# A change to a kernel

A Trainium2 kernel in raw Bass. Each change is traced through the code before it is run; then its result is given, and at the end why.

## The inputs

From the reference program:

~~~python
kernel_name = 'mk_cond_seq_d2_seqx_r2_607cf9'
~~~

The reference program's inputs, by name, type and shape:

~~~text
x: float32 [4, 1024, 512]
cond_256: float32 [4, 128]
L0_cond_norm_w: float32 [512, 128]
L0_cond_up_w: float32 [4096, 512]
L0_cond_down_w: float32 [512, 2048]
L1_cond_Wd: float32 [128, 512]
L1_cond_bd: float32 [128]
L1_cond_Wu: float32 [512, 128]
L1_cond_bu: float32 [512]
L1_cond_Wdd: float32 [65536, 128]
L1_cond_bdd: float32 [65536]
L1_cond_Wdu: float32 [65536, 128]
L1_cond_bdu: float32 [65536]
~~~

## The kernel

This version passes the check below. Parts that the changes do not touch are left out, as marked.

~~~python
from contextlib import ExitStack
import concourse.bass as bass
from concourse import mybir
F32 = mybir.dt.float32
F16 = mybir.dt.float16
BF16 = mybir.dt.bfloat16
F8 = mybir.dt.float8e4
I32 = mybir.dt.int32
ALU = mybir.AluOpType
ACT = mybir.ActivationFunctionType
AX = mybir.AxisListType
P = 128
ROUND = 1.5 * 2.0 ** 23
# ... lines 14 to 19 stand in the diff
    C = cond.shape[1]
    FF = down_w.shape[1]
    BN = Wd.shape[0]
    N = NB * L
    CH = 512
    NCH = N // CH
    TT = CH // P
    KD = D // P
    FT = FF // P
    HB = C // 32
    GROUPS = 16
    UNITS, NAT, NATT = 128, 3, 5
    assert C == P and BN == P and D == CH and L == 2 * CH and NB == 4 and FT == 16 and TT == 4 and KD == 4
    xt = x.rearrange("b l d -> (b l) d")
    ot = out.rearrange("b l d -> (b l) d")
    x1_dram = nc.dram_tensor("x1_scratch", (N, D), F32, kind="Internal").ap()
    delta_dram = nc.dram_tensor("delta_scratch", (GROUPS, P, 512), F32, kind="Internal").ap()
    delta_of = delta_dram.rearrange("g (t q b) (y k m) -> y b (g t) k q m", t=4, q=8, b=NB, y=2, k=2)
    def rows(ap, c):
        return ap[bass.ds(c * CH, CH), :].rearrange("(t p) d -> p t d", p=P)
    with ExitStack() as ctx:
        def sb(name, shape, dt):
            return ctx.enter_context(nc.sbuf_tensor(name, shape, dt))
        def sem(name):
            return ctx.enter_context(nc.semaphore(name))
        w_hi_reg = sb("w_hi", [P, KD * FF], F32)
        w_lo_reg = sb("w_lo", [P, KD * FF], F32)
        w_hi = w_hi_reg[:, :].bitcast(F16).rearrange("p (k f) -> p k f", k=KD)
        w_lo = w_lo_reg[:, :].bitcast(F16).rearrange("p (k f) -> p k f", k=KD)
        wqT = sb("wqT", [P, FT, D], F8)
        base_wd = sb("base_wd", [P, KD * BN], F32)
        base_wu = sb("base_wu", [P, D], F32)
# ... lines 52 to 56 left out
        xh = x_halves[:, :, 0]
        xl = x_halves[:, :, 1]
        xn = sb("xn", [P, TT, D], F32)
        xn_lo = xn[:, :, :].bitcast(F16)[:, :, 0:D]
        xn_hi = sb("xn_hi", [P, TT, D], F16)
        sc_row = sb("sc_row", [P, D], F32)
        xr = sb("xr", [P, 2, D], F32)
# ... lines 64 to 70 left out
        bu_bc = sb("bu_bc", [P, D], F32)
        identf = sb("identf", [P, P], F32)
        identb = sb("identb", [P, P], BF16)
        ones = sb("ones", [P, P], F32)
        cond_rows = sb("cond_rows", [NB, C], F32)
        condT = sb("condT", [P, NB], F32)
        cond4 = sb("cond4", [P, HB, NB], F32)
        cond_diag = sb("cond_diag", [P, HB, 32], F32)
        sc = sb("sc", [P, KD, NB], F32)
        sc_now = sb("sc_now", [P, KD], F32)
        sc_abs = sb("sc_abs", [P, KD, NB], F32)
        absmax = sb("absmax", [P, 1], F32)
        allmax = sb("allmax", [P, 1], F32)
        max_diag = sb("max_diag", [1, 1], F32)
# ... lines 85 to 91 stand in the diff
        winv = sb("winv", [P, 2 * FT], F32)
        ss = sb("ss", [P, TT], F32)
        rstd = sb("rstd", [P, TT], F32)
        mhalf = sb("mhalf", [P, TT], F32)
# ... lines 96 to 104 left out
        bank = [ctx.enter_context(nc.psum_tensor(f"bank{i}", [P, 512], F32)) for i in range(8)]
        GATE, VAL = [bank[0], bank[1]], [bank[2], bank[3]]
        Y, HY, TA, TB = bank[4:8]
        def upn(jj, i):
            o = (jj % 3) * 1024 + i * 512
            return qreg[:, o:o + 512]
# ... lines 111 to 115 left out
        def down_rows(dt):
            o = (4, 8, 12, 8)[dt]
            return h[:, o:o + 4, :].rearrange("p a b -> p (a b)")
        base = [s_bc[:, :], xr[:, 0, :], piece(0), piece(1)]
# ... lines 120 to 126 stand in the diff
        down_T = w_lo_reg[:, 0:2 * CH].rearrange("p (a t) -> p a t", a=2)
        delta_d = delta_reg[:, 0:2, :].rearrange("p s e -> p (s e)").rearrange("p (b d) -> p b d", b=NB)
        delta_u = delta_reg[:, 2:4, :].rearrange("p s e -> p (s e)").rearrange("p (k b n) -> p k b n", k=KD, b=NB)
        wd_all = delta_reg[:, 4:6, :].rearrange("p s e -> p (s e)").rearrange("p (b c) -> p b c", b=NB)
        wu_all = delta_reg[:, 6:8, :].rearrange("p s e -> p (s e)").rearrange("p (b d) -> p b d", b=NB)
        x1_bank = [GATE[0], VAL[0], GATE[1], VAL[1]]
        up_bank = [HY, TB, Y, TB]
        down_bank = [TA, HY] + [TA] * (NCH - 2)
        cond_rep = xr[0:NB, 0, :]
        ident_ready, consts_ready = sem("ident_ready"), sem("consts_ready")
        small_in, base_in, cond_in = sem("small_in"), sem("base_in"), sem("cond_in")
        setup_pe, setup_act, setup_dve = (sem(n) for n in ("setup_pe", "setup_act", "setup_dve"))
        max_turned, max_found, max_spread = sem("max_turned"), sem("max_found"), sem("max_spread")
# ... lines 140 to 146 stand in the diff
        piece_in = [sem(f"piece_in{i}") for i in range(2)]
        piece_biased, piece_quant, mean_step, base_done = (sem(n) for n in (
# ... lines 149 to 154 stand in the diff
            "gate_full", "val_full", "gelu_done", "h_done", "abs_done", "max_done"))
        absrun_turned, max_read, scale_step, s_turned, s_bc_done = (sem(n) for n in (
            "absrun_turned", "max_read", "scale_step", "s_turned", "s_bc_done"))
        h_scaled, q_done = sem("h_scaled"), sem("q_done")
        nat_turned, delta_mm, stage_full, stage_free = (sem(n) for n in (
            "nat_turned", "delta_mm", "stage_full", "stage_free"))
        delta_back, delta_turned, layers_ready = (sem(n) for n in ("delta_back", "delta_turned", "layers_ready"))
        xr_in = [sem(f"xr_in{i}") for i in range(2)]
        xr_last = [sem(f"xr_last{t}") for t in range(TT)]
        x1_out = [sem(f"x1_out{i}") for i in range(2)]
        y_full, y_done = sem("y_full"), sem("y_done")
        bu_in, bd_in = sem("bu_in"), sem("bd_in")
        x1_in = [sem(f"x1_in{i}") for i in range(2)]
        x1_turned, x1T_done = sem("x1_turned"), sem("x1T_done")
        round_added, q_done_act = sem("round_added"), sem("q_done_act")
        x1_biased, down_full, relu_done, up_full, up_done = (sem(n) for n in (
            "x1_biased", "down_full", "relu_done", "up_full", "up_done"))
        out_done = [sem(f"out_done{i}") for i in range(2)]
# ... lines 173 to 212 left out
        def _(sp):
            def load_x(c):
                if c == 1:
                    sp.wait_ge(ta_full, KD)
                else:
                    sp.wait_ge(x_turned, 32 * TT * (c - 1))
                sp.dma_start(xn[:, :, :], rows(xt, c)).then_inc(x_in, 16)
            def turn_x(n, t):
                cols = slice(t * P, (t + 1) * P)
                sp.wait_ge(x_hi_done, KD + TT * (n - 1) + t + 1)
                sp.dma_start(xh[:, n % 2, :, cols], xn_hi[:, t, :], transpose=True).then_inc(x_turned, 16)
                sp.wait_ge(x_lo_done, TT * (n - 1) + t + 1)
                sp.dma_start(xl[:, n % 2, :, cols], xn_lo[:, t, :], transpose=True).then_inc(x_turned, 16)
            def load_up(jj):
                if jj >= 3:
                    sp.wait_ge(w_turned, 2 * (jj - 2))
                for i in range(2):
                    r = (jj + FT * i) * P
# ... lines 231 to 324 left out
            for t in range(TT):
                sp.dma_start(xn[:, t, :], xt[t * P:(t + 1) * P, :]).then_inc(x0_in[t], 16)
# ... lines 327 to 332 left out
            sp.dma_start(base[1], bdd.rearrange("(n d) -> n d", d=D)).then_inc(base_in, 16)
# ... lines 334 to 342 left out
            sp.dma_start(bu_bc[:, :], bu.rearrange("(a d) -> a d", a=1).to_broadcast([P, D])).then_inc(bu_in, 16)
# ... lines 344 to 364 left out
            for par in range(2):
                sp.wait_ge(out_done[par], 16 * (NCH // 2 + (TT - 1) * par))
        @block.gpsimd
        def _(pool):
            pool.memset(identf[:, :], 0.0).then_inc(ident_ready, 1)
            pool.memset(identb[:, :], 0.0).then_inc(ident_ready, 1)
            pool.wait_ge(ident_ready, 2)
            for m in (identf, identb):
                pool.affine_select(out=m[:, :], in_=m[:, :], compare_op=ALU.not_equal, fill=1.0, base=0,
                                   pattern=[[-1, P]], channel_multiplier=1).then_inc(ident_ready, 1)
            pool.memset(stage[:, :], 0.0).then_inc(stage_free, 16)
            pool.memset(ones[:, :], 1.0).then_inc(consts_ready, 1)
            pool.memset(mhalf[:, :], -0.5).then_inc(consts_ready, 1)
# ... lines 378 to 389 stand in the diff
            for c in range(NCH):
                par = c % 2
                pool.wait_ge(x1_turned, KD * (c + 1))
                if c >= 2:
                    pool.wait_ge(out_done[par], 16 * (c // 2))
                for t in range(TT):
                    pool.tensor_tensor(out_buf[:, par, t, :], x1_buf[par][:, t, :], bu_bc[:, :],
                                       ALU.add).then_inc(x1_biased, 1)
        @block.scalar
        def _(act):
            def square_x(n, par, t):
                if is_first(n):
# ... lines 402 to 408 stand in the diff
                    act.wait_ge(sc_copied, 1)
# ... lines 410 to 423 stand in the diff
                for i in range(2):
                    m = 2 * jj + i
# ... lines 426 to 434 stand in the diff
            def copy_pieces(i):
                dt, f0 = i // 2, 8 * (i % 2)
                act.wait_ge(ta_full, TA_PIECE + i + 1)
                act.activation(wqT[:, f0:f0 + 8, dt * P:(dt + 1) * P],
                               TA[:, :].bitcast(BF16).rearrange("p (f d) -> p f d", f=8), ACT.Copy, saturate=False).then_inc(ta_freed, 1)
            def round_pair(c, k0):
                for k in (k0, k0 + 1):
                    act.wait_ge(h_scaled, FT * c + k + 1)
                    act.activation(h[:, k, :], h[:, k, :], ACT.Copy, bias=ROUND).then_inc(round_added, 1)
                for k in (k0, k0 + 1):
                    act.wait_ge(round_added, FT * c + k + 1)
                    act.activation(q[:, k, :], h[:, k, :], ACT.Copy, bias=-ROUND).then_inc(q_done, 1)
            def copy_scales(c):
                act.wait_ge(s_turned, c + 1)
                act.activation(s_bc[:, :], TB[:, :], ACT.Copy).then_inc(s_bc_done, 1)
            def read_sums(m):
                act.wait_ge(delta_mm, m + 2)
                act.wait_ge(stage_free, 16 * (m // 2 + 1))
                act.activation(stage[:, :], HY[:, :], ACT.Copy).then_inc(stage_full, 1)
            def run(c, par, b):
                first, last = is_first(c), b is None
                for j in range(FT):
# ... lines 457 to 463 stand in the diff
                                   scale=desc[:, 2 * j + 1:2 * j + 2]).then_inc(gelu_done, 1)
                    if first and j + 2 < FT:
                        w_hi_half(j + 2)
# ... lines 467 to 474 left out
                    if not last:
                        for t in squares_in(c, j):
                            square_x(c + 1, 1 - par, t)
# ... lines 478 to 481 left out
                    if first and 7 <= j < 15:
                        for p in (2 * (j - 7), 2 * (j - 7) + 1):
# ... lines 484 to 486 left out
                            act.activation(piece(p), piece(p), ACT.Copy, scale=wtot[:, 2:3], bias=ROUND).then_inc(piece_biased, 1)
                    if first and j >= 8:
                        copy_pieces(j - 8)
                    if first and j < 6:
                        for m in {4: (4, 5), 5: (6, 7)}.get(j, (j,)):
                            act.wait_ge(rows_in[m // 2], 16)
                            half = down_rows(m // 2)[:, FF // 2 * (m % 2):FF // 2 * (m % 2 + 1)]
                            act.activation(half, half, ACT.Abs, accum_out=wabs[:, m:m + 1]).then_inc(rows_summed, 1)
                    for m in batch_at(c, j):
                        if m % 2 == 1:
                            read_sums(m)
            act.wait_ge(ident_ready, 3)
# ... lines 499 to 511 stand in the diff
            def copy_x1(c, par, slices=range(KD)):
                if not (c < 2) and 0 in slices:
                    act.wait_ge(down_full, c - 1)
                for k in slices:
                    act.wait_ge(x1_turned, KD * c + k + 1)
                    act.activation(x1T[:, par, k, :], x1_bank[k][:, :], ACT.Copy).then_inc(x1T_done, 1)
            def relu_down(c, par):
# ... lines 519 to 521 left out
                act.activation(down_T[:, par, :], down_bank[c][:, :], ACT.Relu, bias=bdc[:, 0:1]).then_inc(relu_done, 1)
            def round_tiles(m0, m1):
                for m in range(m0, m1):
                    k = 2 * m + 1
                    act.wait_ge(h_scaled, FT * (NCH - 1) + k + 1)
                    act.activation(h[:, k, :], h[:, k, :], ACT.Copy, bias=ROUND).then_inc(round_added, 1)
                    act.wait_ge(round_added, FT * (NCH - 1) + m + 1)
                    act.activation(q[:, k, :], h[:, k, :], ACT.Copy, bias=-ROUND).then_inc(q_done_act, 1)
# ... lines 530 to 543 left out
                    copy_x1(c + 1, (c + 1) % 2)
        @block.vector
        def _(dve):
# ... lines 547 to 578 stand in the diff
                    dve.wait_ge(sc_copied, 1)
                dve.wait_ge(x_hi_done, k + 1)
                dve.scalar_tensor_tensor(xl[:, 0, k, :], x_bank(k)[:, :], sc_now[:, k:k + 1], xh[:, 0, k, :],
# ... lines 582 to 588 stand in the diff
            def x_lower(n, t):
                dve.wait_ge(x_hi_done, KD + TT * (n - 1) + t + 1)
                dve.tensor_tensor(xn_lo[:, t, :], xn[:, t, :], xn_hi[:, t, :], ALU.subtract).then_inc(x_lo_done, 1)
            def finish_max(c):
# ... lines 593 to 599 left out
                dve.tensor_scalar(s4[:, :], rs[:, :], 127.0, None, ALU.mult).then_inc(scale_step, 1)
                dve.tensor_scalar(fy[:, :], mc[:, :], wtot[:, 3:4], None, ALU.mult).then_inc(scale_step, 1)
            def quantise(c, k0):
                if k0 == 0:
                    dve.wait_ge(s_bc_done, c + 1)
                for k in (k0, k0 + 1):
                    dve.tensor_tensor(h[:, k, :], h[:, k, :], s_bc[:, :], ALU.mult).then_inc(h_scaled, 1)
            def quant_pieces(i):
# ... lines 608 to 610 left out
                if i > 0:
                    dve.wait_ge(ta_full, TA_PIECE + i)
# ... lines 613 to 631 left out
            def layer_of_batch(b):
                dve.wait_ge(delta_turned, 2 * b + 1)
                dve.scalar_tensor_tensor(wd_all[:, b, :], HY[:, :], DELTA_SCALE, base_wd[:, :],
                                         ALU.mult, ALU.add).then_inc(layers_ready, 1)
                dve.wait_ge(delta_turned, 2 * b + 2)
                dve.scalar_tensor_tensor(wu_all[:, b, :], TB[:, :], DELTA_SCALE, base_wu[:, :],
                                         ALU.mult, ALU.add).then_inc(layers_ready, 1)
            def residual(c, t, bank):
# ... lines 640 to 646 left out
                dve.scalar_tensor_tensor(rows, bank[:, :], fy[:, t:t + 1], rows,
                                         ALU.mult, ALU.add).then_inc(y_done, 1)
# ... lines 649 to 651 left out
            def run(c, par, b):
                first, last = is_first(c), b is None
                for j in range(FT):
# ... lines 655 to 662 left out
                    if not first and 10 <= j < 10 + TT:
                        residual(c - 1, j - 10, Y)
                    if j > 0:
# ... lines 666 to 672 stand in the diff
                        dve.tensor_copy(base_wd[:, :], TA[:, :]).then_inc(ta_freed, 1)
                    if first and j == 3:
                        dve.wait_ge(ta_full, TA_BASE + 2)
                        dve.tensor_copy(base_wu[:, :], TA[:, :]).then_inc(ta_freed, 1)
                    if first and j == 7:
                        dve.wait_ge(ta_full, TA_MEAN + 1)
                        dve.tensor_scalar(wtot[:, 1:2], TA[:, 0:1], 1.0 / (D * FF), 1e-5, ALU.mult,
                                          ALU.max).then_inc(ta_freed, 1)
                        dve.wait_ge(ta_freed, TA_MEAN + 1)
                        dve.reciprocal(wtot[:, 2:3], wtot[:, 1:2]).then_inc(mean_step, 1)
                        dve.tensor_scalar(wtot[:, 3:4], wtot[:, 1:2], 1.0 / 127.0, None, ALU.mult).then_inc(mean_step, 1)
# ... lines 684 to 698 stand in the diff
                    if first and j == 0:
                        dve.wait_ge(base_in, 64)
                        for i in (0, 2):
                            dve.scalar_tensor_tensor(base[i], base[i + 1], DELTA_SCALE, base[i], ALU.mult, ALU.add).then_inc(base_done, 1)
# ... lines 703 to 707 left out
                    if not last:
                        if j == mean_slot(c):
                            mean_square(c + 1)
# ... lines 711 to 715 left out
            dve.tensor_copy(cond_rep.rearrange("b (a r c) -> b a r c", a=HB, r=4),
                            cond_rows[:, :].rearrange("b (a c) -> b a c", a=HB).unsqueeze(2).to_broadcast([NB, HB, 4, 32])
                            ).then_inc(cond_spread, 1)
# ... lines 719 to 728 stand in the diff
            dve.wait_ge(setup_dve, 1)
# ... lines 730 to 772 stand in the diff
                    dve.wait_ge(up_full, TT * c + t + 1)
                    dve.wait_ge(x1_biased, TT * c + t + 1)
                    o = out_buf[:, par, t, :]
                    dve.tensor_tensor(o, up_bank[t][:, :], o, ALU.add).then_inc(up_done, 1)
            def quantise_last(k0):
                c = NCH - 1
                for k in (k0, k0 + 1):
                    dve.tensor_tensor(h[:, k, :], h[:, k, :], s_bc[:, :], ALU.mult).then_inc(h_scaled, 1)
                dve.wait_ge(h_scaled, FT * c + k0 + 1)
                dve.tensor_scalar(q[:, k0, :], h[:, k0, :], ROUND, ROUND, ALU.add, ALU.subtract).then_inc(q_done, 1)
# ... lines 783 to 790 left out
            residual(NCH - 1, 3, x1_bank[3])
            add_up(1, 1)
            for c in range(2, NCH):
# ... lines 794 to 807 stand in the diff
                        mm = pe.transpose(w_bank(jj)[i][:, k * P:(k + 1) * P], upn(jj, i)[:, k * P:(k + 1) * P], identf[:, :])
                    mm.then_inc(w_turned, 1)
            def spread_row(b):
                pe.wait_ge(ta_freed, ta_row(b))
                for k in range(KD):
                    mm = pe.transpose(TA[:, k * P:(k + 1) * P], sc[:, k, b:b + 1].to_broadcast([P, P]), identf[:, :])
                mm.then_inc(ta_full, 1)
            def turn_pieces(i):
                pe.wait_ge(piece_quant, 4 * i + 4)
                pe.wait_ge(ta_freed, TA_PIECE + i)
                for p in (2 * i, 2 * i + 1):
                    for a in range(4):
# ... lines 820 to 834 stand in the diff
                    pe.wait_ge(stage_full, m // 2 + 1)
                cols = slice(256 * (m % 2), 256 * (m % 2) + 256)
                for a in range(HB):
                    for t in range(4):
                        mm = pe.matmul(HY[32 * t:32 * t + 32, cols], cond_diag[:, a, :], natT[:, (4 * m + t) % NATT, :, a, :],
                                       start=(a == 0), stop=(a == HB - 1))
                mm.then_inc(delta_mm, 1)
            def turn_deltas(b):
                if b == 0:
                    pe.wait_ge(delta_back, 16 * NB * (2 + KD))
# ... lines 845 to 848 left out
                for k in range(KD):
                    mm = pe.transpose(HY[:, k * P:(k + 1) * P], delta_d[:, b, k * P:(k + 1) * P], identf[:, :])
                mm.then_inc(delta_turned, 1)
                if b > 0:
                    pe.wait_ge(layers_ready, 2 * b)
                for k in range(KD):
                    mm = pe.transpose(TB[:, k * P:(k + 1) * P], delta_u[:, k, b, :], identf[:, :])
                mm.then_inc(delta_turned, 1)
            def turn_absrun(c):
                pe.wait_ge(max_done, FT * (c + 1))
                if c == NCH - 1:
                    pe.wait_ge(layers_ready, 2 * NB)
                for t in range(TT):
                    mm = pe.transpose(TB[:, t * P:(t + 1) * P], absrun[:, t * P:(t + 1) * P], identf[:, :])
                mm.then_inc(absrun_turned, 1)
            def spread_scales(c):
                pe.wait_ge(scale_step, 4 * c + 3)
                for t in range(TT):
                    mm = pe.transpose(TB[:, t * P:(t + 1) * P], s4[:, t:t + 1].to_broadcast([P, P]), identf[:, :])
                mm.then_inc(s_turned, 1)
            def down_products(c, t):
                if t == 0:
                    pe.wait_ge(ta_freed, TA0)
# ... lines 872 to 874 left out
                for f in range(FT):
                    mm = pe.matmul(Y[:, :], q[:, f, t * P:(t + 1) * P], wqT[:, f, :], start=(f == 0), stop=(f == FT - 1))
                mm.then_inc(y_full, 1)
            def last_down_products():
                for f in range(FT):
# ... lines 880 to 883 left out
                    for t in range(TT):
                        mm = pe.matmul(x1_bank[t][:, :], q[:, f, t * P:(t + 1) * P], wqT[:, f, :], start=(f == 0), stop=(f == FT - 1))
                        if f == FT - 1:
                            mm.then_inc(y_full, 1)
            def run(c, par, b):
                first, last = is_first(c), b is None
                if not first:
                    pe.wait_ge(x_turned, 32 * TT * c)
# ... lines 892 to 902 stand in the diff
                        delta_products(m)
                    if last and 10 <= j < 14:
                        turn_deltas(j - 10)
                    if first and j in (2, 3):
                        if j == 2:
                            pe.wait_ge(base_done, 2)
                        pe.wait_ge(ta_freed, TA_BASE + j - 2)
# ... lines 910 to 917 stand in the diff
                        pe.wait_ge(mean_step, 1)
                        pe.wait_ge(ta_freed, TA_MEAN)
                        pe.matmul(TA[:, 0:1], ones[:, :], wtot[:, 0:1], start=True, stop=True).then_inc(ta_full, 1)
                    if not (first and j < 2):
                        pe.wait_ge(h_done, n - 1)
                    up_products(par, j, VAL[j % 2], val_full)
                    if not first and j == 0:
                        spread_scales(c - 1)
                    if row_in(c, j):
                        spread_row(b)
                    if first and j >= 8:
# ... lines 929 to 945 stand in the diff
            mm.then_inc(setup_pe, 1)
            keep_busy(6)
            pe.wait_ge(setup_act, 1)
            pe.wait_ge(cond_copied, 2)
# ... lines 950 to 970 stand in the diff
                    pe.wait_ge(x1_in[par], 16 * (b + 1))
                for k in slices:
                    if c == 2:
# ... lines 974 to 978 left out
                    for t in range(TT):
                        mm = pe.transpose(x1_bank[k][:, t * P:(t + 1) * P], x1_buf[par][:, t, k * P:(k + 1) * P], identf[:, :])
                    mm.then_inc(x1_turned, 1)
            def down_layer(c, b, par):
# ... lines 983 to 986 left out
                for k in range(KD):
                    mm = pe.matmul(down_bank[c][:, :], wd_all[:, b, k * BN:(k + 1) * BN], x1T[:, par, k, :], start=(k == 0), stop=(k == KD - 1))
                mm.then_inc(down_full, 1)
            def up_layer(c, b, par):
                pe.wait_ge(relu_done, c + 1)
                for t in range(TT):
# ... lines 993 to 998 left out
                    pe.matmul(up_bank[t][:, :], down_T[:, par, t * P:(t + 1) * P],
# ... lines 1000 to 1036 left out
~~~

## The check

Each version is built for the chip and then run in the instruction-level simulator with its race detector on. The run must end, and the outputs must be finite and agree with the reference within bounds. A version can fail by a data race, a semaphore race, a deadlock, NaN or inf, wrong values, a read of memory that it has not written, or a refusal by the build. The simulator fills memory that was never written with NaN and refuses most reads of bytes that still belong to an earlier tile.

## Change 1, to the kernel above

~~~diff
--- before.py
+++ after.py
@@ -14,6 +14,8 @@
 DELTA_SCALE = 0.1
 EPS = 1e-6
 X_BITS = 9
+EXPONENT = 0x7F800000
+ONE_EXPONENT = 2.0 ** 23
 W_BITS = 14
 def conditioned_block(nc, x, cond, norm_w, up_w, down_w, Wd, bd, Wu, bu, Wdd, bdd, Wdu, bdu, out):
     NB, L, D = x.shape
@@ -85,7 +87,6 @@
         max_row = sb("max_row", [1, 1], F32)
         pow2 = sb("pow2", [P, 1], F32)
         inv2 = sb("inv2", [P, 1], F32)
-        exps = sb("exps", [P, 1], I32)
         desc = sb("desc", [P, 2 * FT], F32)
         wss = sb("wss", [P, 2 * FT], F32)
         wexp = sb("wexp", [P, 2 * FT], I32)
@@ -120,7 +121,7 @@
         def w_bank(jj):
             return (GATE[1], VAL[1]) if jj == 1 else (Y, TB)
         def x_bank(k):
-            return (GATE[0], TA, VAL[0], HY)[k]
+            return (GATE[1], TA, VAL[0], HY)[k]
         x1_buf = [xn, x_split[:, 0, :].rearrange("p (t d) -> p t d", t=TT)]
         x1T = w_hi_reg[:, 0:2 * KD * CH].rearrange("p (a k t) -> p a k t", a=2, k=KD)
         out_buf = w_hi_reg[:, 2 * KD * CH:].rearrange("p (a t d) -> p a t d", a=2, t=TT)
@@ -140,7 +141,7 @@
         desc_done, cond_spread, cond_turned, cond_copied, cond_ready, sc_copied = (sem(n) for n in ("desc_done", "cond_spread", "cond_turned", "cond_copied", "cond_ready", "sc_copied"))
         nat_in = [sem(f"nat_in{t}") for t in range(NAT)]
         upn_in = [sem(f"upn_in{i}") for i in range(3)]
-        w_squared, w_expd, w_scaled, w_turned = sem("w_squared"), sem("w_expd"), sem("w_scaled"), sem("w_turned")
+        w_squared, w_expd, w_scaled, w1_scaled, w_turned = sem("w_squared"), sem("w_expd"), sem("w_scaled"), sem("w1_scaled"), sem("w_turned")
         w_hi_done, w_lo_done = sem("w_hi_done"), sem("w_lo_done")
         rows_in = [sem(f"rows_in{i}") for i in range(4)]
         rows_summed = sem("rows_summed")
@@ -149,6 +150,7 @@
             "piece_biased", "piece_quant", "mean_step", "base_done"))
         x0_in = [sem(f"x0_in{t}") for t in range(TT)]
         x_in, x_squared, ms_done, x_rstd, x_scaled = sem("x_in"), sem("x_squared"), sem("ms_done"), sem("x_rstd"), sem("x_scaled")
+        x2_squared, x2_scaled = sem("x2_squared"), sem("x2_scaled")
         ta_full, ta_freed, x_hi_done, x_lo_done, x_turned = (sem(n) for n in (
             "ta_full", "ta_freed", "x_hi_done", "x_lo_done", "x_turned"))
         gate_full, val_full, gelu_done, h_done, abs_done, max_done = (sem(n) for n in (
@@ -378,12 +380,15 @@
             pool.memset(cond_diag[:, :, :], 0.0).then_inc(consts_ready, 1)
             pool.wait_ge(consts_ready, 3)
             def norm_x(n):
-                pool.wait_ge(ms_done, n + 1)
+                pool.wait_ge(ms_done, n + 2)
                 pool.tensor_tensor(rstd[:, :], ss[:, :], mhalf[:, :], ALU.pow).then_inc(x_rstd, 1)
             def run(c, par, b):
                 if b is not None:
                     norm_x(c + 1)
-            norm_x(0)
+            for i in range(2):
+                two = slice(2 * i, 2 * i + 2)
+                pool.wait_ge(ms_done, i + 1)
+                pool.tensor_tensor(rstd[:, two], ss[:, two], mhalf[:, two], ALU.pow).then_inc(x_rstd, 1)
             chunks(run)
             pool.wait_ge(bu_in, 16)
             pool.wait_ge(h_scaled, FT * NCH)
@@ -402,7 +407,7 @@
                     act.wait_ge(x0_in[t], 16)
                 elif t == 0:
                     act.wait_ge(x_in, 16 * n)
-                    act.wait_ge(x_rstd, n)
+                    act.wait_ge(x_rstd, n + 1)
                 act.activation(xl[:, par, t, :].bitcast(BF16), xn[:, t, :], ACT.Square, accum_out=ss[:, t:t + 1]).then_inc(x_squared, 1)
             def x_hi_first(k):
                 if k == 0:
@@ -410,14 +415,14 @@
                 act.wait_ge(ta_full, k + 1)
                 act.activation(xh[:, 0, k, :], x_bank(k)[:, :], ACT.Copy, scale=sc_now[:, k:k + 1]).then_inc(x_hi_done, 1)
             def x_high(n, t):
-                act.wait_ge(x_scaled, TT * n + t + 1)
+                act.wait_ge(x_scaled, TT * n + t)
                 if t == 0 and n > 1:
                     act.wait_ge(x_turned, 32 * TT * (n - 1))
                 act.activation(xn_hi[:, t, :], xn[:, t, :], ACT.Copy).then_inc(x_hi_done, 1)
             def copy_row(b):
                 act.wait_ge(ta_full, ta_row(b) + 1)
                 if b > 0:
-                    act.wait_ge(x_scaled, TT * 2 * b)
+                    act.wait_ge(x_scaled, TT * 2 * b - 1)
                 act.activation(sc_row[:, :], TA[:, :], ACT.Copy).then_inc(ta_freed, 1)
             def w_square(jj):
                 act.wait_ge(upn_in[jj % 3], 32 * (jj // 3 + 1))
@@ -426,9 +431,10 @@
                     if m > 0:
                         act.wait_ge(w_squared, m)
                     act.activation(xr[:, 1, :], upn(jj, i), ACT.Square, accum_out=wss[:, m:m + 1]).then_inc(w_squared, 1)
-            def w_hi_half(jj):
-                for i in range(2):
-                    m, ft = 2 * jj + i, jj + FT * i
+            def w_hi_half(jj, halves=range(2)):
+                for p in halves:
+                    i = 1 - p
+                    m, ft = 2 * jj + p, jj + FT * i
                     act.wait_ge(w_turned, m + 1)
                     act.activation(w_hi[:, :, ft * P:(ft + 1) * P],
                                    w_bank(jj)[i][:, :].rearrange("p (k f) -> p k f", k=KD), ACT.Copy).then_inc(w_hi_done, 1)
@@ -457,7 +463,7 @@
                     n = FT * c + j
                     act.wait_ge(gate_full, n + 1)
                     if first:
-                        act.wait_ge(desc_done, max(1, j - 1))
+                        act.wait_ge(desc_done, max(1, j))
                     if not (first and j < 2):
                         act.wait_ge(max_done, n - 1)
                     act.activation(g[:, j % 2, :], GATE[j % 2][:, :], ACT.Gelu,
@@ -499,13 +505,20 @@
             act.activation(unused[:, :], identf[:, 0:1], ACT.Gelu).then_inc(stage_full, 1)
             act.wait_ge(setup_pe, 1)
             act.activation(g[:, 1, :], GATE[0][:, :], ACT.Copy).then_inc(setup_act, 1)
-            for t in range(TT - 2):
+            for t in (0, 1, 3):
                 square_x(0, 0, t)
             w_square(0)
+            act.wait_ge(x_rstd, 2)
+            act.activation(xn[:, 2, :], xn[:, 2, :], ACT.Copy, scale=rstd[:, 2:3]).then_inc(x2_scaled, 1)
             w_square(1)
-            w_hi_half(0)
-            for k in range(KD):
+            x_hi_first(0)
+            w_hi_half(0, (0,))
+            for k in range(1, KD):
                 x_hi_first(k)
+            w_hi_half(0, (1,))
+            for i in (1, 0):
+                act.wait_ge(w_expd, 6)
+                act.activation(upn(1, i), upn(1, i), ACT.Copy, scale=winv[:, 2 + i:3 + i]).then_inc(w1_scaled, 1)
             w_square(2)
             w_hi_half(1)
             chunks(run)
@@ -547,32 +560,30 @@
             def w_exponents(jj):
                 a, b = 2 * jj, 2 * jj + 2
                 dve.wait_ge(w_squared, 2 * jj + 2)
-                dve.tensor_scalar(wexp[:, a:b], wss[:, a:b].bitcast(I32), 24, None,
-                                  ALU.logical_shift_right).then_inc(w_expd, 1)
-                dve.wait_ge(w_expd, 5 * jj + 1)
-                dve.tensor_scalar(winv[:, a:b].bitcast(I32), wexp[:, a:b], -1.0, 190.0 + W_BITS,
+                dve.tensor_scalar(wexp[:, a:b], wss[:, a:b].bitcast(I32), 24, 23,
+                                  ALU.logical_shift_right, ALU.logical_shift_left).then_inc(w_expd, 1)
+                dve.wait_ge(w_expd, 3 * jj + 1)
+                dve.tensor_scalar(winv[:, a:b].bitcast(I32), wexp[:, a:b], -1.0, (190.0 + W_BITS) * ONE_EXPONENT,
                                   ALU.mult, ALU.add).then_inc(w_expd, 1)
-                dve.tensor_scalar(desc[:, a:b].bitcast(I32), wexp[:, a:b], 1.0, 64.0 - W_BITS,
+                dve.tensor_scalar(desc[:, a:b].bitcast(I32), wexp[:, a:b], 1.0, (64.0 - W_BITS) * ONE_EXPONENT,
                                   ALU.mult, ALU.add).then_inc(w_expd, 1)
-                dve.wait_ge(w_expd, 5 * jj + 3)
-                dve.tensor_scalar(winv[:, a:b].bitcast(I32), winv[:, a:b].bitcast(I32), 23, None,
-                                  ALU.logical_shift_left).then_inc(w_expd, 1)
-                dve.tensor_scalar(desc[:, a:b].bitcast(I32), desc[:, a:b].bitcast(I32), 23, None,
-                                  ALU.logical_shift_left).then_inc(w_expd, 1)
-                dve.wait_ge(w_expd, 5 * jj + 5)
-            def w_scale(jj):
-                for i in range(2):
+                dve.wait_ge(w_expd, 3 * jj + 3)
+            def w_scale(jj, halves=range(2)):
+                for i in (1 - p for p in halves):
                     m = 2 * jj + i
                     dve.tensor_scalar(upn(jj, i), upn(jj, i), winv[:, m:m + 1], None, ALU.mult).then_inc(w_scaled, 1)
-            def w_lo_half(jj):
-                for i in range(2):
-                    m, ft = 2 * jj + i, jj + FT * i
+            def scale_descales(a, b):
+                dve.tensor_scalar(desc[:, a:b], desc[:, a:b], pow2[:, 0:1], 2.0 ** -X_BITS, ALU.mult, ALU.mult).then_inc(desc_done, 1)
+            def w_lo_half(jj, halves=range(2)):
+                for p in halves:
+                    i = 1 - p
+                    m, ft = 2 * jj + p, jj + FT * i
                     cols = slice(ft * P, (ft + 1) * P)
                     dve.wait_ge(w_hi_done, m + 1)
                     dve.tensor_tensor(w_lo[:, :, cols], w_bank(jj)[i][:, :].rearrange("p (k f) -> p k f", k=KD),
                                       w_hi[:, :, cols], ALU.subtract).then_inc(w_lo_done, 1)
             def mean_square(n):
-                dve.wait_ge(x_squared, TT * (n + 1))
+                dve.wait_ge(x_squared, TT * (n + 1) - 1)
                 dve.tensor_scalar(ss[:, :], ss[:, :], 1.0 / D, EPS, ALU.mult, ALU.add).then_inc(ms_done, 1)
             def x_lo_first(k):
                 if k == 0:
@@ -582,7 +593,7 @@
                                          ALU.mult, ALU.subtract).then_inc(ta_freed, 1)
             def scale_x(n, t, b):
                 if t == 0:
-                    dve.wait_ge(x_rstd, n + 1)
+                    dve.wait_ge(x_rstd, n + 2)
                     dve.wait_ge(ta_freed, ta_row(b) + 1)
                 dve.scalar_tensor_tensor(xn[:, t, :], xn[:, t, :], rstd[:, t:t + 1], sc_row[:, :],
                                          ALU.mult, ALU.mult).then_inc(x_scaled, 1)
@@ -666,7 +677,7 @@
                         turn_units(c, j)
                     if last and 11 <= j < 15:
                         layer_of_batch(j - 11)
-                    if first and j + 2 < FT:
+                    if first and 1 <= j < FT - 2:
                         w_lo_half(j + 2)
                     if first and j == 2:
                         dve.wait_ge(ta_full, TA_BASE + 1)
@@ -684,15 +695,16 @@
                     dve.wait_ge(gelu_done, n + 1)
                     dve.wait_ge(val_full, n + 1)
                     if first:
-                        dve.wait_ge(desc_done, max(1, j - 1))
+                        dve.wait_ge(desc_done, max(1, j))
                     else:
                         dve.wait_ge(q_done, FT * (c - 1) + j + 1)
                     dve.scalar_tensor_tensor(h[:, j, :], VAL[j % 2][:, :], desc[:, 2 * j:2 * j + 1], g[:, j % 2, :],
                                              ALU.mult, ALU.mult).then_inc(h_done, 1)
+                    if first and j == 0:
+                        w_lo_half(2)
                     if first and j + 3 < FT:
                         w_exponents(j + 3)
-                        dve.tensor_scalar(desc[:, 2 * j + 6:2 * j + 8], desc[:, 2 * j + 6:2 * j + 8],
-                                          pow2[:, 0:1], 2.0 ** -X_BITS, ALU.mult, ALU.mult).then_inc(desc_done, 1)
+                        scale_descales(2 * j + 6, 2 * j + 8)
                         w_scale(j + 3)
                     if j == FT - 1:
                         absolute_max(c, j)
@@ -719,10 +731,16 @@
             dve.wait_ge(cond_turned, 1)
             dve.tensor_copy(condT[:, :], VAL[0][:, 0:NB]).then_inc(cond_copied, 1)
             dve.tensor_copy(cond4[:, :, :], VAL[0][:, NB:NB + HB * NB].rearrange("p (a b) -> p a b", a=HB)).then_inc(cond_copied, 1)
-            for t in range(TT - 2, TT):
-                dve.wait_ge(x0_in[t], 16)
-                dve.scalar_tensor_tensor(xl[:, 0, t, :].bitcast(BF16), xn[:, t, :], 1.0, xn[:, t, :], ALU.mult, ALU.mult,
-                                         accum_out=ss[:, t:t + 1]).then_inc(x_squared, 1)
+            dve.wait_ge(consts_ready, 3)
+            dve.wait_ge(cond_copied, 2)
+            for r in range(4):
+                q4 = slice(32 * r, 32 * r + 32)
+                dve.tensor_copy(cond_diag[q4, :, NB * r:NB * r + NB], cond4[q4, :, :]).then_inc(cond_ready, 1)
+            dve.wait_ge(x0_in[2], 16)
+            dve.scalar_tensor_tensor(xl[:, 0, 2, :].bitcast(BF16), xn[:, 2, :], 1.0, xn[:, 2, :], ALU.mult, ALU.mult,
+                                     accum_out=ss[:, 2:3]).then_inc(x2_squared, 1)
+            dve.wait_ge(x_squared, 2)
+            dve.tensor_scalar(ss[:, 0:2], ss[:, 0:2], 1.0 / D, EPS, ALU.mult, ALU.add).then_inc(ms_done, 1)
             dve.wait_ge(setup_pe, 2)
             dve.tensor_scalar(sc[:, :, :], GATE[1][:, 0:KD * NB].rearrange("p (k b) -> p k b", k=KD), 1.0, None,
                               ALU.add).then_inc(setup_dve, 1)
@@ -730,43 +748,41 @@
             dve.scalar_tensor_tensor(sc_abs[:, :, :], sc[:, :, :], -1.0, sc[:, :, :], ALU.mult, ALU.max).then_inc(setup_dve, 1)
             dve.wait_ge(setup_dve, 2)
             dve.tensor_reduce(absmax[:, 0:1], sc_abs[:, :, :].rearrange("p k b -> p (k b)"), AX.X, ALU.max).then_inc(setup_dve, 1)
-            mean_square(0)
+            dve.wait_ge(x_squared, 3)
+            dve.wait_ge(x2_squared, 1)
+            dve.tensor_scalar(ss[:, 2:4], ss[:, 2:4], 1.0 / D, EPS, ALU.mult, ALU.add).then_inc(ms_done, 1)
+            dve.wait_ge(x_rstd, 1)
+            for t in range(2):
+                dve.tensor_scalar(xn[:, t, :], xn[:, t, :], rstd[:, t:t + 1], None, ALU.mult).then_inc(x_scaled, 1)
             dve.wait_ge(max_turned, 1)
             dve.tensor_reduce(max_row[:, :], VAL[1][0:1, 0:P], AX.X, ALU.max).then_inc(max_found, 1)
             dve.wait_ge(max_found, 1)
             dve.tensor_scalar(max_diag[:, :], identf[0:1, 0:1], max_row[:, 0:1], None, ALU.mult).then_inc(max_found, 1)
-            dve.wait_ge(x_rstd, 1)
-            for t in range(TT):
-                dve.tensor_scalar(xn[:, t, :], xn[:, t, :], rstd[:, t:t + 1], None, ALU.mult).then_inc(x_scaled, 1)
+            dve.wait_ge(x_rstd, 2)
+            dve.tensor_scalar(xn[:, 3, :], xn[:, 3, :], rstd[:, 3:4], None, ALU.mult).then_inc(x_scaled, 1)
             w_exponents(0)
-            w_scale(0)
+            w_scale(0, (0,))
             dve.wait_ge(max_spread, 1)
             dve.tensor_scalar(allmax[:, :], VAL[1][:, P:P + 1], 2.0 ** -100, 2.0 ** 126, ALU.max, ALU.min).then_inc(setup_dve, 1)
             dve.wait_ge(setup_dve, 4)
-            dve.tensor_scalar(exps[:, :], allmax[:, :].bitcast(I32), 23, None, ALU.logical_shift_right).then_inc(setup_dve, 1)
+            dve.tensor_scalar(pow2[:, :].bitcast(I32), allmax[:, :].bitcast(I32), EXPONENT, None, ALU.bitwise_and).then_inc(setup_dve, 1)
             dve.wait_ge(setup_dve, 5)
-            dve.tensor_scalar(inv2[:, :].bitcast(I32), exps[:, :], -1.0, 254.0, ALU.mult, ALU.add).then_inc(setup_dve, 1)
-            dve.tensor_scalar(pow2[:, :].bitcast(I32), exps[:, :], 23, None, ALU.logical_shift_left).then_inc(setup_dve, 1)
+            dve.tensor_scalar(inv2[:, :].bitcast(I32), pow2[:, :].bitcast(I32), -1.0, 254.0 * ONE_EXPONENT, ALU.mult, ALU.add).then_inc(setup_dve, 1)
             dve.wait_ge(setup_dve, 6)
-            dve.tensor_scalar(inv2[:, :].bitcast(I32), inv2[:, :].bitcast(I32), 23, None, ALU.logical_shift_left).then_inc(setup_dve, 1)
-            dve.wait_ge(setup_dve, 8)
+            dve.tensor_scalar(sc_now[:, :], sc[:, :, 0], inv2[:, 0:1], 2.0 ** X_BITS, ALU.mult, ALU.mult).then_inc(sc_copied, 1)
+            w_exponents(1)
+            w_scale(0, (1,))
+            x_lo_first(0)
+            w_lo_half(0, (0,))
+            for k in range(1, KD):
+                x_lo_first(k)
+            w_lo_half(0, (1,))
+            scale_descales(0, 4)
             dve.tensor_scalar(sc[:, :, :], sc[:, :, :], inv2[:, 0:1], 2.0 ** X_BITS, ALU.mult, ALU.mult).then_inc(setup_dve, 1)
-            dve.wait_ge(setup_dve, 9)
-            dve.tensor_copy(sc_now[:, :], sc[:, :, 0]).then_inc(sc_copied, 1)
-            w_lo_half(0)
-            for k in range(KD):
-                x_lo_first(k)
-            w_exponents(1)
-            w_scale(1)
             w_exponents(2)
-            dve.tensor_scalar(desc[:, 0:6], desc[:, 0:6], pow2[:, 0:1], 2.0 ** -X_BITS, ALU.mult, ALU.mult).then_inc(desc_done, 1)
             w_scale(2)
+            scale_descales(4, 6)
             w_lo_half(1)
-            dve.wait_ge(consts_ready, 3)
-            dve.wait_ge(cond_copied, 2)
-            for r in range(4):
-                q4 = slice(32 * r, 32 * r + 32)
-                dve.tensor_copy(cond_diag[q4, :, NB * r:NB * r + NB], cond4[q4, :, :]).then_inc(cond_ready, 1)
             chunks(run)
             def add_up(c, par, tiles=range(TT)):
                 for t in tiles:
@@ -794,14 +810,17 @@
                 add_up(c, c % 2)
         @block.tensor
         def _(pe):
-            def turn_w(jj):
-                for i in range(2):
-                    m = 2 * jj + i
-                    pe.wait_ge(w_scaled, m + 1)
+            def turn_w(jj, halves=range(2)):
+                for p in halves:
+                    i, m = 1 - p, 2 * jj + p
                     if jj == 1:
+                        pe.wait_ge(w1_scaled, p + 1)
+                        pe.wait_ge(ta_freed, 1)
                         pe.wait_ge(setup_dve, 4)
+                    else:
+                        pe.wait_ge(w_scaled, m + 1 - 2 * (jj > 1))
                     if jj == 2:
-                        pe.wait_ge(w_lo_done, i + 1)
+                        pe.wait_ge(w_lo_done, p + 1)
                     if jj > 2:
                         pe.wait_ge(w_lo_done, m - 1)
                     for k in range(KD):
@@ -820,15 +839,55 @@
                         o = (4 * (p % 2) + a) * P
                         mm = pe.transpose(TA[:, :].bitcast(BF16)[:, o:o + P], piece_q(p)[:, a * P:(a + 1) * P], identb[:, :])
                 mm.then_inc(ta_full, 1)
-            def up_products(par, ft, bank, done, x_waits=False):
+            def up_products(par, ft, bank, done):
                 cols = slice(ft * P, (ft + 1) * P)
                 for k in range(KD):
-                    if x_waits:
-                        pe.wait_ge(ta_freed, k + 1)
                     pe.matmul(bank[:, :], w_hi[:, k, cols], xh[:, par, k, :], start=(k == 0), stop=False)
                     pe.matmul(bank[:, :], w_hi[:, k, cols], xl[:, par, k, :], start=False, stop=False)
                     mm = pe.matmul(bank[:, :], w_lo[:, k, cols], xh[:, par, k, :], start=False, stop=(k == KD - 1))
                 mm.then_inc(done, 1)
+            def first_products():
+                gate, val = slice(FT * P, (FT + 1) * P), slice(0, P)
+                def high_high(k, cols, bank):
+                    pe.matmul(bank[:, :], w_hi[:, k, cols], xh[:, 0, k, :], start=(k == 0), stop=False)
+                def high_low(k, cols, bank):
+                    return pe.matmul(bank[:, :], w_hi[:, k, cols], xl[:, 0, k, :], start=False, stop=(k == KD - 1))
+                def low_high(k, cols, bank):
+                    pe.matmul(bank[:, :], w_lo[:, k, cols], xh[:, 0, k, :], start=False, stop=False)
+                pe.wait_ge(w_hi_done, 1)
+                pe.wait_ge(x_hi_done, 1)
+                high_high(0, gate, GATE[0])
+                turn_w(0, (1,))
+                pe.wait_ge(ta_freed, 1)
+                high_low(0, gate, GATE[0])
+                pe.wait_ge(x_hi_done, 2)
+                high_high(1, gate, GATE[0])
+                pe.wait_ge(w_lo_done, 1)
+                low_high(0, gate, GATE[0])
+                low_high(1, gate, GATE[0])
+                pe.wait_ge(x_hi_done, 3)
+                high_high(2, gate, GATE[0])
+                low_high(2, gate, GATE[0])
+                pe.wait_ge(ta_freed, 2)
+                high_low(1, gate, GATE[0])
+                pe.wait_ge(x_hi_done, 4)
+                high_high(3, gate, GATE[0])
+                low_high(3, gate, GATE[0])
+                for k in (2, 3):
+                    pe.wait_ge(ta_freed, k + 1)
+                    mm = high_low(k, gate, GATE[0])
+                mm.then_inc(gate_full, 1)
+                pe.wait_ge(w_hi_done, 2)
+                for k in range(KD):
+                    high_high(k, val, VAL[0])
+                turn_w(1)
+                pe.wait_ge(w_lo_done, 2)
+                for k in range(KD):
+                    low_high(k, val, VAL[0])
+                for k in range(KD):
+                    mm = high_low(k, val, VAL[0])
+                mm.then_inc(val_full, 1)
+                turn_w(2)
             def delta_products(m):
                 pe.wait_ge(nat_turned, 4 * m + 4)
                 if m % 2 == 0:
@@ -892,11 +951,14 @@
                     pe.wait_ge(h_done, FT * c - 1)
                 for j in range(FT):
                     n = FT * c + j
+                    if first and j == 0:
+                        first_products()
+                        continue
                     if first:
                         pe.wait_ge(w_lo_done, 2 * j + 2)
                     if not (first and j < 2):
                         pe.wait_ge(gelu_done, n - 1)
-                    up_products(par, FT + j, GATE[j % 2], gate_full, first and j == 0)
+                    up_products(par, FT + j, GATE[j % 2], gate_full)
                     if not first and j == 0:
                         turn_absrun(c - 1)
                     for m in batch_at(c, j):
@@ -910,8 +972,6 @@
                         for k in range(KD):
                             mm = pe.transpose(TA[:, k * P:(k + 1) * P], base[2 * (j - 2)][:, k * P:(k + 1) * P], identf[:, :])
                         mm.then_inc(ta_full, 1)
-                    if first and j == 0:
-                        turn_w(1)
                     if first and j + 2 < FT:
                         turn_w(j + 2)
                     if first and j == 7:
@@ -929,17 +989,18 @@
                         turn_pieces(j - 8)
                     if not first and 9 <= j < 9 + TT:
                         down_products(c - 1, j - 9)
-            def keep_busy(count):
+            def keep_busy(count, bank=Y):
                 for _ in range(count):
-                    pe.matmul(Y[:, 0:P], identb[:, :], identb[:, :], start=True, stop=True)
+                    pe.matmul(bank[:, 0:P], identb[:, :], identb[:, :], start=True, stop=True)
             pe.wait_ge(ident_ready, 4)
+            keep_busy(8)
             pe.wait_ge(cond_in, 16)
             pe.wait_ge(cond_spread, 1)
             pe.transpose(VAL[0][:, 0:NB], cond_rows[:, :], identf[0:NB, 0:NB]).then_inc(delta_mm, 1)
             for a in range(HB):
                 mm = pe.transpose(VAL[0][:, NB * (a + 1):NB * (a + 2)], cond_rep[:, a * P:(a + 1) * P], identf[0:NB, 0:NB])
             mm.then_inc(cond_turned, 1)
-            keep_busy(5)
+            keep_busy(4)
             pe.wait_ge(small_in, 16)
             for k in range(KD):
                 mm = pe.transpose(GATE[0][:, k * P:(k + 1) * P], g[:, 0, k * P:(k + 1) * P], identf[:, :])
@@ -950,21 +1011,28 @@
             for k in range(KD):
                 mm = pe.matmul(GATE[1][:, k * NB:(k + 1) * NB], g[:, 1, k * P:(k + 1) * P], condT[:, :], start=True, stop=True)
             mm.then_inc(setup_pe, 1)
-            keep_busy(6)
+            keep_busy(9)
             pe.wait_ge(setup_dve, 3)
             pe.wait_ge(consts_ready, 3)
             pe.matmul(VAL[1][0:1, 0:P], absmax[:, :], identf[:, :], start=True, stop=True).then_inc(max_turned, 1)
-            keep_busy(6)
+            keep_busy(4)
+            for t in range(2):
+                pe.wait_ge(x_scaled, t + 1)
+                for k in range(KD):
+                    pe.transpose(x_bank(k)[:, t * P:(t + 1) * P], xn[:, t, k * P:(k + 1) * P], identf[:, :])
             pe.wait_ge(max_found, 2)
             pe.matmul(VAL[1][:, P:P + 1], ones[0:1, :], max_diag[:, :], start=True, stop=True).then_inc(max_spread, 1)
-            keep_busy(10)
-            for t in range(TT):
-                pe.wait_ge(x_scaled, t + 1)
-                for k in range(KD):
+            keep_busy(4)
+            pe.wait_ge(x_scaled, 3)
+            pe.wait_ge(x2_scaled, 1)
+            for k in range(KD):
+                for t in (2, 3):
                     mm = pe.transpose(x_bank(k)[:, t * P:(t + 1) * P], xn[:, t, k * P:(k + 1) * P], identf[:, :])
-                    if t == TT - 1:
-                        mm.then_inc(ta_full, 1)
-            turn_w(0)
+                mm.then_inc(ta_full, 1)
+            keep_busy(4)
+            turn_w(0, (0,))
+            pe.wait_ge(setup_dve, 4)
+            keep_busy(16, VAL[1])
             chunks(run)
             def turn_x1(c, b, par, slices=range(KD)):
                 if 0 in slices:
~~~

### Trace

1. Hunks in order:
- Constants `EXPONENT`, `ONE_EXPONENT`; `exps` removed.
- `x_bank(0)` moves from GATE[0] to GATE[1].
- New semaphores `w1_scaled`, `x2_squared`, `x2_scaled`.
- Pool norm of chunk 0 is split in two; later `ms_done`/`x_rstd` waits rise by one.
- `x_scaled` and `x_squared` waits fall by one.
- `w_hi_half`, `w_lo_half`, `turn_w`, `w_scale` go gate half first.
- `desc_done` waits become `max(1, j)`.
- ACT set-up scales xn tile 2 and both `upn(1, i)`.
- `w_exponents` takes three instructions, not five.
- DVE set-up is reordered: cond_diag early, `sc` scaled late.
- PE gets `first_products`, a `continue` at j=0, and other `keep_busy` counts and banks.

2. Chunk 0 norm. ACT squares t=0,1,3 (`x_squared` 3); DVE squares t=2 (`x2_squared` 1). DVE takes `ss[:, 0:2]` after `x_squared` 2, which in ACT order means t=0,1. It takes `ss[:, 2:4]` after `x_squared` 3 and `x2_squared` 1. Pool waits `ms_done` 1, then 2, and gives `x_rstd` 1, then 2. Each half touches its own columns. For n=1, `square_x` waits `x_rstd` 2, `mean_square` waits 4*2-1=7=3+4, `ms_done` becomes 3, `norm_x(1)` waits 3, and `scale_x` waits `x_rstd` 3. For n=7 the total of `x_squared` is 3+28=31=4*8-1. The counts agree.

3. `x_scaled`: DVE gives 3 in chunk 0 (t=0,1,3). `x_high(1, 0)` waits 4, the first tile of chunk 1. `copy_row(1)` waits 7, all of chunk 1. PE waits 1, 2, then 3 with `x2_scaled` 1. ACT writes xn tile 2 after `x_rstd` 2, which comes after the DVE read of that tile. The reload in `load_x(1)` waits `ta_full` 4, after every transpose.

4. Do the exponent sums stay exact in fp32? Shift right 24, then left 23, gives e·2^23 with e below 128. (204-e)·2^23 and (e+50)·2^23 are small multiples of 2^23, exact in fp32 and below 2^31. `bitwise_and` with 0x7F800000 keeps the exponent of a positive `allmax`, the same value as the old shift pair. The Trainium skill on scalar operands says bit-vector mode passes immediates as raw patterns; 255·2^23 is also a value fp32 holds exactly. 254·2^23 minus those bits is exact, and the 2^126 clamp keeps the result positive. Both shifts are bitwise operations, so the pair does not mix modes. The values match the old ones.

5. `w_expd`: each jj gives three. jj=0 waits 1 and 3, jj=1 waits 4 and 6, jj=2 waits 7 and 9. ACT's wait for 6 covers `winv[:, 2:4]`. `scale_descales(0, 4)` follows the wait for 6 and the `setup_dve` 5 that covers pow2, giving `desc_done` 1; (4,6) gives 2; the loop at j gives j+3. Column pair j needs max(1, j), as now waited. For j=3 that is 3, from pass j=0.

6. Halves: p=0 gives i=1, ft=16 (gate); `w_hi_done` 1 is therefore gate, 2 is val. `winv` is indexed with 2*jj+i in DVE and with 2+i in ACT, both matching `wss`. `w_scaled` has 2 from jj=0, none from jj=1, then 4 after jj=2; the waits are m+1-2 = 3 and 4. For jj=3 they are 5 and 6. `turn_w(2)` p=0 writes TB after `w_lo_done` 1, the last read of TB. `turn_w(3)` waits 5, the TB read of jj=2. Slot refill `load_up(4)` waits `w_turned` 4, after both transposes of slot 1.

7. Banks. GATE[1] holds the cond products, read by DVE before `setup_dve` 1; the x transposes wait `x_scaled` 1, later in DVE order. VAL[0] was read by the cond copies earlier still. GATE[0] was read by ACT before `setup_act` 1, which PE has waited for. `keep_busy(16, VAL[1])` writes VAL[1] after `setup_dve` 4, the allmax read. The earlier `keep_busy` calls write Y, which nobody reads until the val half of jj=0 arrives. `turn_w(1)` writes VAL[1], then GATE[1], with `ta_freed` 1 closing the read by `x_lo_first(0)`; `x_hi_first(0)` came before that. Val products in VAL[0] start after `ta_freed` 4, so bank 2's readers are gone.

8. `first_products` data. `high_high(k)` waits `x_hi_done` k+1; `low_high` waits `w_lo_done` 1 for gate, 2 for val; each `high_low(k)` has `ta_freed` k+1. `start` is set only on the first matmul into each bank, and the interleaved transposes go to Y, VAL[1] and GATE[1], so `first_mm` clears no open group. All twelve products per bank appear: gate hh 0-3, lh 0-3, hl 0,1,2,3. The stop is on hl 3, the last.

9. Is there a cycle in set-up? DVE gives `x_scaled` 2 before waiting `max_turned`, which PE sent earlier. PE then waits `max_found` 2 and sends `max_spread`. DVE's third x tile needs `x_rstd` 2 from Pool, which needs ACT squares only. ACT: `w_square(1)` comes before `x_hi_first(0)`, so DVE's `w_exponents(1)` (`w_squared` 4) is met. `w_scaled` 2 is given before `x_lo_first(0)`. PE does `turn_w(0, (1,))` after `x_hi_done` 1 and `w_hi_done` 1. ACT's second half of `w_hi_half(0)` then runs, and DVE's w_lo val half follows. ACT's `w1_scaled` and `w_square(2)` precede `w_hi_half(1)`, which needs `turn_w(1)`; PE reaches that after `ta_freed` 4 and `w_hi_done` 2. DVE's `w_lo_half(1)` comes last. No cycle.

10. Loop j=0: PE's `turn_w(2)` ends `first_products`; ACT does `w_hi_half(2)` after gelu; DVE now does `w_lo_half(2)` after h. Neither h(0) nor gelu(0) depends on it. At j=1 PE waits `w_lo_done` 4, given before the loop, which also closes readers of GATE[1] and VAL[1]. At j=2 it waits 6. DVE at j=1 runs `w_lo_half(3)`, at j=13 `w_lo_half(15)`, so none is skipped.

11. The `continue` skips `batch_at(0, 0)` and `row_in(0, 0)`. If either held, ACT or DVE would wait forever. Their definitions are left out. Chunk 1's row is hardly wanted at j=0, and HY is still an x bank then; no printed line shows a loss.

12. `sc` is now scaled after `x_lo_first(3)`. Is `spread_row(0)` still behind it? Its `ta_freed` wait alone might be met by 4, but PE reaches j≥1 only after `w_lo_done` 4, from `w_lo_half(1)`, which DVE queues later than the `sc` write. The skill page describes VectorE's queue as strict FIFO, and the counter comes from a later instruction there. `sc_now` reads the unscaled `sc` with the same factors, after `setup_dve` 6, so chunk 0 is unchanged. The old waits for 8 and 9 are gone with their increments; 7 increments remain and no printed wait asks for more than 6.

13. cond_diag copies wait `consts_ready` 3 and `cond_copied` 2 as before; only their place moved. xl scratch is overwritten by `x_lo_first` after `x_squared` 3 and DVE's own square.

14. No fault was found. The riskiest new access is `turn_w(1)` into GATE[1], closed by `pe.wait_ge(ta_freed, 1)`; next is the late `sc` write, closed by `w_lo_done` 4. The remaining doubt is the skipped j=0 slots and unseen waits. The forecast is a pass.

Verdict before the run: it passes the check (chance of passing: 82 in 100).

### Result

The version passed the check.

## Why change 1 passed

A near version failed with a semaphore race:

~~~text
SemaphoreRace: Activation (I-838) increments semaphore 149:x_scaled from 2 to 3 and is not ordered after PE (I-4832)'s wait for it >= 1, which can be met by DVE (I-2489) (incremented it to 1) and also by this update: on hardware the wait may pass after either.
~~~

From that version to this one (the hunks that bear on the fault; 6 others are left out):

~~~diff
--- before.py
+++ after.py
@@ -151,5 +151,5 @@
         x0_in = [sem(f"x0_in{t}") for t in range(TT)]
         x_in, x_squared, ms_done, x_rstd, x_scaled = sem("x_in"), sem("x_squared"), sem("ms_done"), sem("x_rstd"), sem("x_scaled")
-        x2_squared = sem("x2_squared")
+        x2_squared, x2_scaled = sem("x2_squared"), sem("x2_scaled")
         ta_full, ta_freed, x_hi_done, x_lo_done, x_turned = (sem(n) for n in (
             "ta_full", "ta_freed", "x_hi_done", "x_lo_done", "x_turned"))
@@ -416,5 +416,5 @@
                 act.activation(xh[:, 0, k, :], x_bank(k)[:, :], ACT.Copy, scale=sc_now[:, k:k + 1]).then_inc(x_hi_done, 1)
             def x_high(n, t):
-                act.wait_ge(x_scaled, TT * n + t + 1)
+                act.wait_ge(x_scaled, TT * n + t)
                 if t == 0 and n > 1:
                     act.wait_ge(x_turned, 32 * TT * (n - 1))
@@ -423,5 +423,5 @@
                 act.wait_ge(ta_full, ta_row(b) + 1)
                 if b > 0:
-                    act.wait_ge(x_scaled, TT * 2 * b)
+                    act.wait_ge(x_scaled, TT * 2 * b - 1)
                 act.activation(sc_row[:, :], TA[:, :], ACT.Copy).then_inc(ta_freed, 1)
             def w_square(jj):
@@ -509,5 +510,5 @@
             w_square(0)
             act.wait_ge(x_rstd, 2)
-            act.activation(xn[:, 2, :], xn[:, 2, :], ACT.Copy, scale=rstd[:, 2:3]).then_inc(x_scaled, 1)
+            act.activation(xn[:, 2, :], xn[:, 2, :], ACT.Copy, scale=rstd[:, 2:3]).then_inc(x2_scaled, 1)
             w_square(1)
             x_hi_first(0)
@@ -1022,5 +1024,6 @@
             pe.matmul(VAL[1][:, P:P + 1], ones[0:1, :], max_diag[:, :], start=True, stop=True).then_inc(max_spread, 1)
             keep_busy(4)
-            pe.wait_ge(x_scaled, TT)
+            pe.wait_ge(x_scaled, 3)
+            pe.wait_ge(x2_scaled, 1)
             for k in range(KD):
                 for t in (2, 3):
~~~

The easiest break was the count that releases the chunk 0 transposes. Two engines now scale tiles of `xn`: DVE tiles 0, 1 and 3, ACT tile 2. PE waits with `pe.wait_ge(x_scaled, t + 1)` for t=0 and 1.

In the near version ACT's scaling also did `.then_inc(x_scaled, 1)`. Both engines are released by Pool: DVE's tile 0 waits for `x_rstd` 1, ACT's tile 2 for `x_rstd` 2. Nothing orders ACT's increment after PE's wait. DVE increments `ms_done` for the second time before it scales tile 0, so ACT's increment could meet the wait for 1 while tile 0 is unscaled. The message names this: Activation's update from 2 to 3 is not ordered after PE's wait for >= 1, which DVE's increment also meets.

Here ACT writes `.then_inc(x2_scaled, 1)`, and PE reads tiles 2 and 3 after `pe.wait_ge(x_scaled, 3)` and `pe.wait_ge(x2_scaled, 1)`. DVE alone increments `x_scaled`, in queue order, so count t+1 means tile t for t=0 and 1, and 3 means tile 3. Chunk 0 gives three, hence `TT * n + t` and `TT * 2 * b - 1`. The rule behind the message: a wait on a lower count than the total of both engines' increments must not be reachable by an increment of the other engine that is ordered neither after the wait nor after the increments that the wait counts.

On a chip. No chip run of this version is shown, and a pass in the simulator leaves that open.

The trace in hindsight. The forecast was right. A clause of step 9 was false: it says that `x_rstd` 2 needs ACT squares only, but it also needs DVE's square of tile 2 (`x2_squared` 1) and DVE's two `ms_done` updates; these stand before the third x tile in DVE's queue, so no cycle follows. Step 3 decided it: it counts "DVE gives 3 in chunk 0 (t=0,1,3)" and pairs PE's wait for 3 with `x2_scaled` 1, which keeps the counter to one engine. It did not ask what a shared counter would do, and step 14 ranked `turn_w(1)` and the late `sc` write as riskier, so the place nearest to failure was counted but not named. Steps 11 and 12 rest on left-out definitions of `batch_at`, `row_in` and `ta_row`; the pass settles in the simulator that skipping j=0 loses nothing and that `spread_row(0)` reads the scaled `sc`.

To carry over. When a change moves part of a loop's work to a second engine, list every engine that increments each semaphore and check that no wait on a lower count can be met by an increment of the other engine that is ordered neither after the wait nor after the increments it counts; then recount later waits on it.
